# A change to a kernel

A Trainium2 kernel in Tile for eight cores. Each change is traced through the code before it is run; then its result is given, and at the end why.

## The inputs

From the reference program:

~~~python
kernel_name = 'mk_flamingo_gated_d1_seqx_r4_0c01fd'
~~~

The reference program's inputs, by name, type and shape, before any split over the cores:

~~~text
x: bfloat16 [16, 128, 256]
ctx_1024: bfloat16 [16, 128, 256]
g_xattn: bfloat16 [1]
g_ffn: bfloat16 [1]
L0_xattn_igate_w: bfloat16 [8, 768]
L0_xattn_igate_b: bfloat16 [8]
L0_xattn_fgate_w: bfloat16 [8, 768]
L0_xattn_fgate_b: bfloat16 [8]
L0_xattn_norm_w: bfloat16 [256]
L0_ffn_rw1: bfloat16 [256, 1024]
L0_ffn_rb1: bfloat16 [1024]
L0_ffn_rw2: bfloat16 [1024, 8]
L0_ffn_rb2: bfloat16 [8]
L0_ffn_ew1: bfloat16 [8, 256, 1024]
L0_ffn_eb1: bfloat16 [8, 1024]
L0_ffn_ew2: bfloat16 [8, 1024, 256]
L0_ffn_eb2: bfloat16 [8, 256]
~~~

## The kernel

This version passes the check below.

~~~python
import contextlib
import concourse.bass as bass
from concourse import mybir
from concourse.kernels.custom_comms.operand import get_peer_info
from concourse.libnrt import PhysicalAddress, logical_to_physical_core_id
F32 = mybir.dt.float32
BF16 = mybir.dt.bfloat16
F16 = mybir.dt.float16
I32 = mybir.dt.int32
U32 = mybir.dt.uint32
ALU = mybir.AluOpType
ACTF = mybir.ActivationFunctionType
AX = mybir.AxisListType
ENG = mybir.EngineType
CORES = ("core_a", "core_b", "hbm")
P = 128
NS = 512
ST = 128
NST = NS // ST
CAP = 1024.0
G = 40
def input_shard_spec():
    return {
        "x": (CORES, None, None),
        "ctx_1024": (CORES, None, None),
    }
def core(arm, logical):
    return PhysicalAddress.from_phys(logical_to_physical_core_id(logical, arm.node_id_4), node_id=arm.node_id_4)
def kernel(tc, ins, outs):
    nc = tc.nc
    out = outs[0]
    pid = nc.vector.partition_id()
    with (
        tc.sbuf_pool(name="const", bufs=1) as cp,
        tc.sbuf_pool(name="work", bufs=1) as wp,
        tc.sbuf_pool(name="hbuf", bufs=3) as hp,
        tc.psum_pool(name="psA", bufs=4) as pA,
        contextlib.ExitStack() as stack,
        tc.manual_schedule(engines={ENG.PE, ENG.Activation, ENG.DVE, ENG.Pool}),
    ):
        def bank(shape, dt=F32, name="pa"):
            return pA.tile(shape, dt, tag="a", name=name)
        xs = wp.tile([P, 2, 256], BF16, name="xs")
        cs = wp.tile([P, 2, 256], BF16, name="cs")
        nc.sync.dma_start(out=xs[:], in_=ins["x"].rearrange("b s c -> s b c"))
        nc.scalar.dma_start(out=cs[:], in_=ins["ctx_1024"].rearrange("b s c -> s b c"))
        gw = wp.tile([8, 2, 768], BF16, name="gw")
        nc.sync.dma_start(out=gw[:, 0, :], in_=ins["L0_xattn_igate_w"][:, :])
        nc.scalar.dma_start(out=gw[:, 1, :], in_=ins["L0_xattn_fgate_w"][:, :])
        brow = wp.tile([1, 160], BF16, name="brow")
        nc.vector.memset(brow[:], 0.0)
        wz = cp.tile([P, 512], BF16, name="wz")
        nc.vector.memset(wz[:], 0.0)
        ones = cp.tile([P, 256], BF16, name="ones")
        nc.vector.memset(ones[:], 1.0)
        nc.sync.dma_start(out=brow[0:1, 32:40], in_=ins["L0_xattn_igate_b"][:].unsqueeze(0))
        nc.scalar.dma_start(out=brow[0:1, 96:104], in_=ins["L0_xattn_fgate_b"][:].unsqueeze(0))
        nc.scalar.preload_act_table_set("natural_log_exp_and_others")
        eps = cp.tile([P, 1], F32, name="eps")
        nc.vector.memset(eps[:], 1e-5)
        one1 = cp.tile([P, 1], F32, name="one1")
        nc.vector.memset(one1[:], 1.0)
        epb = cp.tile([P, 1], F32, name="epb")
        nc.vector.memset(epb[:], 1e-6 * 1e-5 ** 0.5)
        onesf = cp.tile([P, P], F32, name="onesf")
        nc.vector.memset(onesf[:], 1.0)
        wT = wp.tile([P, 6, 160], BF16, name="wT")
        nc.vector.memset(wT[:], 0.0)
        ahl = wp.tile([P, P], BF16, name="ahl")
        nc.vector.memset(ahl[:], 0.0)
        mhl = wp.tile([P, P], BF16, name="mhl")
        nc.vector.memset(mhl[:], 0.0)
        rw1 = wp.tile([P, 2, 1024], BF16, name="rw1")
        nwg = wp.tile([P, 258], BF16, name="nwg")
        brows = wp.tile([P, P], BF16, name="brows")
        nc.vector.memset(brows[64:P, :], 0.0)
        rb2 = wp.tile([1, 8], BF16, name="rb2")
        rw2 = wp.tile([P, 8, 8], BF16, name="rw2")
        eb2 = wp.tile([8, 256], BF16, name="eb2")
        w1 = [wp.tile([P, 2, 1024], BF16, name=f"w1_{e}") for e in range(8)]
        w2 = [wp.tile([P, 8, 256], BF16, name=f"w2_{e}") for e in range(8)]
        def load_w(e):
            nc.sync.dma_start(out=w1[e][:], in_=ins["L0_ffn_ew1"][e].rearrange("(k p) h -> p k h", p=P))
            nc.sync.dma_start(out=w2[e][:], in_=ins["L0_ffn_ew2"][e].rearrange("(k p) c -> p k c", p=P))
        nc.sync.dma_start(out=rw1[:], in_=ins["L0_ffn_rw1"].rearrange("(k p) h -> p k h", p=P))
        nc.sync.dma_start(out=nwg[:, 256:257], in_=ins["g_xattn"][:].partition_broadcast(P))
        nc.sync.dma_start(out=nwg[:, 257:258], in_=ins["g_ffn"][:].partition_broadcast(P))
        nc.sync.dma_start(out=nwg[:, 0:256], in_=ins["L0_xattn_norm_w"][:].partition_broadcast(P))
        nc.sync.dma_start(out=brows[64:72, :], in_=ins["L0_ffn_rb1"][:].rearrange("(k p) -> k p", p=P))
        nc.sync.dma_start(out=brows[0:64, :], in_=ins["L0_ffn_eb1"].rearrange("e (k p) -> (e k) p", p=P))
        nc.sync.dma_start(out=rw2[:], in_=ins["L0_ffn_rw2"].rearrange("(k p) e -> p k e", p=P))
        load_w(0)
        nc.sync.dma_start(out=rb2[:], in_=ins["L0_ffn_rb2"][:].unsqueeze(0))
        nc.sync.dma_start(out=eb2[:], in_=ins["L0_ffn_eb2"][:, :])
        for e in range(1, 8):
            load_w(e)
        call = wp.tile([8, 8], BF16, name="call")
        every = [wp.tile([P, 8, 256], BF16, name=f"every{b}") for b in range(2)]
        cc = stack.enter_context(
            tc.collective(replica_groups=[list(range(8))], shared_outs=[call[:], every[0][:], every[1][:]], sems=3)
        )
        d0 = cp.tile([P, P], F32, name="d0")
        nc.gpsimd.iota(d0[:], [[1, P]], base=0, channel_multiplier=-1, allow_small_or_imprecise_dtypes=True)
        ident = cp.tile([P, P], BF16, name="ident")
        nc.vector.tensor_scalar(ident[:], d0[:], 0.0, None, ALU.is_equal)
        selv = cp.tile([P, 16], F32, name="selv")
        nc.gpsimd.iota(selv[:], [[-32, 2], [-1, 8]], base=0, channel_multiplier=1, allow_small_or_imprecise_dtypes=True)
        sel0 = cp.tile([P, 16], F32, name="sel0")
        nc.gpsimd.tensor_scalar(sel0[:], selv[:], 0.0, None, ALU.is_equal)
        sels = cp.tile([P, 16], F32, name="sels")
        nc.gpsimd.tensor_scalar(sels[:], selv[:], 64.0, None, ALU.is_equal)
        nc.gpsimd.tensor_tensor(sels[:], sels[:], sel0[:], ALU.add)
        sel = cp.tile([P, 16, P], BF16, name="sel")
        nc.gpsimd.tensor_copy(out=sel[:], in_=sels[:].unsqueeze(2).broadcast_to([P, 16, P]))
        sel5 = sel[:].rearrange("p (b c j) s -> p b c j s", b=2, c=2)
        vau = wp.tile([P, 2, 8, 33], BF16, name="vau")
        nc.gpsimd.memset(vau[:, :, :, 32:33], 1.0)
        vs = wp.tile([P, 2, 8], F32, name="vs")
        iota8 = cp.tile([P, 8], F32, name="iota8")
        nc.gpsimd.iota(iota8[:], [[1, 8]], base=0, channel_multiplier=0, allow_small_or_imprecise_dtypes=True)
        iota1 = cp.tile([P, 256], F16, name="iota1")
        nc.gpsimd.iota(iota1[:], [[1, 256]], base=1, channel_multiplier=0, allow_small_or_imprecise_dtypes=True)
        iotas = cp.tile([P, NS], F16, name="iotas")
        nc.gpsimd.iota(iotas[:], [[1, NS]], base=0, channel_multiplier=0, allow_small_or_imprecise_dtypes=True)
        tri = cp.tile([8, 8], F32, name="tri")
        nc.gpsimd.iota(tri[:], [[1, 8]], base=0, channel_multiplier=-1, allow_small_or_imprecise_dtypes=True)
        nc.gpsimd.tensor_scalar(tri[:], tri[:], 0.0, None, ALU.is_gt)
        trb = cp.tile([8, P], BF16, name="trb")
        slot = cp.tile([P, NST], F32, name="slot")
        nc.gpsimd.iota(slot[:], [[ST, NST]], base=0, channel_multiplier=1, allow_small_or_imprecise_dtypes=True)
        slot7 = cp.tile([P, 2], F32, name="slot7")
        nc.gpsimd.iota(slot7[:], [[P, 2]], base=0, channel_multiplier=1, allow_small_or_imprecise_dtypes=True)
        identf = cp.tile([P, P], F32, name="identf")
        nc.gpsimd.tensor_scalar(identf[:], d0[:], 0.0, None, ALU.is_equal)
        upper = cp.tile([P, P], BF16, name="upper")
        nc.gpsimd.tensor_scalar(upper[:], d0[:], 0.0, None, ALU.is_gt)
        mask = cp.tile([P, P], BF16, name="mask")
        st = {}
        def ln_stats(src, b, nm):
            if nm not in st:
                st[nm] = (
                    wp.tile([P, 2, 6], F32, name=f"st{nm}"),
                    wp.tile([P, 2, 2], F32, name=f"mv{nm}"),
                    wp.tile([P, 2], F32, name=f"rs{nm}"),
                )
            s_, mv, _ = st[nm]
            nc.vector.bn_stats(out=s_[:, b, :], in_=src[:, b, :])
            nc.vector.bn_aggr(out=mv[:, b, :], in_=s_[:, b, :])
        def ln_rstd(nm, bs=slice(0, 2)):
            _, mv, rs = st[nm]
            nc.scalar.activation(rs[:, bs], mv[:, bs, 1], ACTF.Ln, bias=eps[:])
            nc.scalar.activation(rs[:, bs], rs[:, bs], ACTF.Exp, scale=-0.5)
        def ln_apply(src, dst, b, nm, eng):
            _, mv, rs = st[nm]
            eng.tensor_scalar(dst[:, b, :], src[:, b, :], mv[:, b, 0:1], rs[:, b:b + 1], ALU.subtract, ALU.mult)
        with tc.psum_pool(name="psE", bufs=3) as pE, tc.psum_pool(name="psW", bufs=1) as pW:
            def small(shape, dt=F32, name="pe"):
                return pE.tile(shape, dt, tag="e", name=name)
            pwm = pW.tile([P, 512], F32, name="pwm")
            gates_ = []
            def warm(n, gate=None):
                for _ in range(n):
                    if gate is None:
                        nc.tensor.matmul(pwm[:], wz[:, 0:P], wz[:], start=True, stop=True)
                    else:
                        nc.tensor.matmul(pwm[0:1, :], gate[:], wz[:], start=True, stop=True)
            def gate():
                t = wp.tile([P, 1], BF16, name=f"gt{len(gates_)}")
                gates_.append(t)
                nc.vector.memset(t[:], 0.0)
                return t
            def tp(src, b, name):
                pt = small([P, 2, P], BF16, name=name)
                for c in range(2):
                    nc.tensor.transpose(pt[:, c, :], src[:, b, c * P:(c + 1) * P], ident[:])
                return pt
            cT = wp.tile([P, 2, 256], BF16, name="cT")
            qT = wp.tile([P, 2, 256], BF16, name="qT")
            q = wp.tile([P, 2, 256], BF16, name="q")
            xT = wp.tile([P, 2, 256], BF16, name="xT")
            warm(5)
            for b in range(2):
                ln_stats(xs, b, "1")
            ln_rstd("1")
            nc.vector.tensor_scalar(mask[:], d0[:], 0.0, -30000.0, ALU.is_lt, ALU.mult)
            for b in range(2):
                pt = tp(cs, b, "ptc")
                nc.vector.tensor_copy(out=cT[:, :, b * P:(b + 1) * P], in_=pt[:])
            pw = small([P, 6, 2, 8], BF16, name="pw")
            for j in range(6):
                for i in range(2):
                    nc.tensor.transpose(pw[:, j, i, :], gw[:, i, j * P:(j + 1) * P], ident[0:8, 0:8])
            nc.scalar.copy(wT[:, :, 32:160].rearrange("p j (g x) -> p j g x", x=64)[:, :, :, 0:8], pw[:])
            warm(3)
            pls = []
            def mask_mm():
                pl = bank([P, 2, 2, P], name="pl")
                nc.tensor.matmul(
                    pl[:].rearrange("p b c s -> p (b c) s"), ident[:],
                    mask[:].unsqueeze(1).broadcast_to([P, 4, P]), start=True, stop=False, skip_group_check=True,
                )
                pls.append(pl)
            mask_mm()
            for b in range(2):
                ln_apply(xs, q, b, "1", nc.vector)
            for b in range(2):
                pt = tp(q, b, "ptq")
                if b:
                    nc.scalar.copy(qT[:, :, b * P:(b + 1) * P], pt[:])
                else:
                    nc.vector.tensor_copy(out=qT[:, :, b * P:(b + 1) * P], in_=pt[:])
            for b in range(2):
                c3 = cs[:, b, :].rearrange("p (h d) -> p h d", d=32)
                nc.vector.tensor_reduce(vs[:, b, :], c3, AX.X, ALU.add)
            vw = wp.tile([P, 2, 8, 32], BF16, name="vw")
            nwt3 = nwg[:, 0:256].rearrange("p (h d) -> p h d", d=32)
            for b in range(2):
                c3 = cs[:, b, :].rearrange("p (h d) -> p h d", d=32)
                nc.vector.scalar_tensor_tensor(
                    vau[:, b, :, 0:32], vs[:, b, :].unsqueeze(2).broadcast_to([P, 8, 32]), -1.0 / 32, c3, ALU.mult, ALU.add
                )
                nc.gpsimd.tensor_tensor(vw[:, b], vau[:, b, :, 0:32], nwt3, ALU.mult)
            pg = small([P, P], name="pg")
            lst = [(brow[0:1, 32:160], ones[0:1, 0:P]), (brow[0:1, 0:P], ones[0:1, 0:P])]
            for j in (2, 3, 4, 5, 0, 1):
                for b in range(2):
                    lo = 32 - 32 * b
                    src = qT if j < 2 else cT
                    lst.append((wT[:, j, lo:lo + P], src[:, j % 2, b * P:(b + 1) * P]))
            for i, (l, r) in enumerate(lst):
                nc.tensor.matmul(pg[:], l, r, start=(i == 0), stop=(i == len(lst) - 1))
            fz = wp.tile([G, P], F32, name="fz")
            ab = wp.tile([G, P], F32, name="ab")
            ig = wp.tile([G, P], F32, name="ig")
            nc.scalar.activation(ab[:], pg[64:64 + G, :], ACTF.Abs)
            nc.scalar.activation(ab[:], ab[:], ACTF.Exp, scale=-1.0)
            nc.scalar.activation(ab[:], ab[:], ACTF.Ln, bias=one1[0:G, :])
            nc.vector.tensor_scalar(fz[:], pg[64:64 + G, :], 0.0, None, ALU.min)
            nc.vector.tensor_copy(out=ig[:], in_=pg[0:G, :])
            qk = []
            for j in range(4):
                pq = small([P, 2, 2, P], name="pq")
                for b in range(2):
                    for c in range(2):
                        nc.tensor.matmul(
                            pq[:, b, c, :],
                            cT[32 * j:32 * j + 32, c, b * P:(b + 1) * P],
                            qT[32 * j:32 * j + 32, c, b * P:(b + 1) * P],
                            start=True, stop=True,
                        )
                qs = wp.tile([P, 512], BF16, name=f"qk{j}")
                nc.scalar.activation(
                    qs[:], pq[:].rearrange("p b c s -> p (b c s)"), ACTF.Copy, scale=32.0 ** -0.5
                )
                qk.append(qs)
                if j < 3:
                    mask_mm()
            pb_ = small([P, 72], BF16, name="pbias")
            nc.tensor.transpose(pb_[:], brows[0:72, :], ident[0:72, 0:72])
            bcol = wp.tile([P, 72], F32, name="bcol")
            tg = wp.tile([P, 2], F32, name="tg")
            nc.scalar.activation(tg[:], nwg[:, 256:258], ACTF.Exp, scale=-2.0)
            lf = wp.tile([G, P], F32, name="lf")
            nc.vector.tensor_tensor(lf[:], fz[:], ab[:], ALU.subtract)
            F = wp.tile([G, P], F32, name="F")
            nc.vector.tensor_tensor_scan(F[:], onesf[0:G, :], lf[:], 0.0, ALU.mult, ALU.add)
            a = wp.tile([G, P], F32, name="a")
            nc.vector.tensor_tensor(a[:], ig[:], F[:], ALU.subtract)
            M = wp.tile([G, P], F32, name="M")
            nc.vector.tensor_tensor_scan(M[:], a[:], a[:], -3.0e38, ALU.max, ALU.max)
            nc.gpsimd.tensor_copy(out=ahl[0:G, :], in_=a[:])
            nc.gpsimd.tensor_tensor(ahl[64:64 + G, :], a[:], ahl[0:G, :], ALU.subtract)
            nc.vector.tensor_scalar(mhl[0:G, :], M[:], -1.0, None, ALU.mult)
            nc.vector.scalar_tensor_tensor(mhl[64:64 + G, :], M[:], -1.0, mhl[0:G, :], ALU.mult, ALU.subtract)
            mxd = wp.tile([G, P], F32, name="mxd")
            nc.vector.tensor_tensor(mxd[:], F[:], M[:], ALU.add)
            nc.vector.tensor_copy(out=bcol[:], in_=pb_[:])
            nc.gpsimd.tensor_scalar(tg[:], tg[:], 1.0, None, ALU.add)
            nc.vector.reciprocal(tg[:], tg[:])
            nc.gpsimd.tensor_scalar(tg[:], tg[:], 2.0, -1.0, ALU.mult, ALU.add)
            nc.vector.tensor_copy(out=trb[:], in_=tri[:, bass.ds(pid, 1)].broadcast_to([8, P]))
            for b in range(2):
                nc.gpsimd.memset(every[b][:], 0.0)
            eT7 = wp.tile([P, 2, 256], BF16, name="eT7")
            nc.gpsimd.memset(eT7[:], 0.0)
            eS = []
            for i in range(3):
                eS.append(wp.tile([P, 2, 256], BF16, name=f"eS{i}"))
                nc.gpsimd.memset(eS[i][:], 0.0)
            base = wp.tile([P, 9], F32, name="base")
            nc.gpsimd.memset(base[:, 0:1], 0.0)
            CT = []
            D = []
            for j in range(4):
                nc.tensor.matmul(pls[j][:], ahl[:], sel5[:, :, :, j, :], start=False, stop=False, skip_group_check=True)
                for b in range(2):
                    for c in range(2):
                        nc.tensor.matmul(
                            pls[j][:, b, c, :], sel5[:, b, c, j, :], mhl[:], start=False, stop=True, skip_group_check=True
                        )
                d = wp.tile([P, 512], BF16, name=f"D{j}")
                nc.scalar.activation(d[:], pls[j][:].rearrange("p b c s -> p (b c s)"), ACTF.Exp)
                D.append(d)
            for j in range(4):
                C = wp.tile([P, 2, 2, P], BF16, name=f"C{j}")
                nc.vector.tensor_tensor(C[:].rearrange("p b c s -> p (b c s)"), qk[j][:], D[j][:], ALU.mult)
                CT.append(C)
            pmx = small([P, G], name="pmx")
            nc.tensor.transpose(pmx[:], mxd[:], identf[0:G, 0:G])
            nx = wp.tile([P, 2, 8], F32, name="nx")
            for b in range(2):
                nc.scalar.activation(nx[:, b, :], pmx[:, 32 * b:32 * b + 8], ACTF.Exp, scale=-1.0)
            pcw = [bank([P, 8, 32], name="pcw") for b in range(2)]
            cv = [small([P, 8, 33], name="pc") for b in range(2)]
            for h in (0, 4, 1, 5, 2, 6, 3, 7):
                for b in range(2):
                    nc.tensor.matmul(cv[b][:, h, :], CT[h % 4][:, b, h // 4, :], vau[:, b, h, :], start=True, stop=True)
                    nc.tensor.matmul(pcw[b][:, h, :], CT[h % 4][:, b, h // 4, :], vw[:, b, h, :], start=True, stop=True)
            warm(7)
            nrm = wp.tile([P, 2, 8], F32, name="nrm")
            n2 = wp.tile([P, 2, 8], F32, name="n2")
            cw = wp.tile([P, 2, 8, 32], F32, name="cw")
            sq = wp.tile([P, 2, 8, 32], F32, name="sq")
            vr = wp.tile([P, 2, 8], F32, name="vr")
            x1 = wp.tile([P, 2, 256], F32, name="x1")
            xn = wp.tile([P, 2, 256], BF16, name="xn")
            def normalizer(b):
                nc.vector.scalar_tensor_tensor(nrm[:, b, :], cv[b][:, :, 32], -1.0, nx[:, b, :], ALU.mult, ALU.max)
                nc.vector.tensor_tensor(nrm[:, b, :], cv[b][:, :, 32], nrm[:, b, :], ALU.max)
            nc.scalar.activation(sq[:, 1], cv[1][:, :, 0:32], ACTF.Square)
            normalizer(0)
            nc.scalar.activation(sq[:, 0], cv[0][:, :, 0:32], ACTF.Square)
            normalizer(1)
            nc.scalar.activation(n2[:], nrm[:], ACTF.Square, bias=epb[:], scale=1e-5 ** 0.5)
            nc.scalar.activation(cw[:, 1], pcw[1][:], ACTF.Copy, scale=tg[:, 0:1])
            for b in (1, 0):
                nc.vector.tensor_reduce(vr[:, b, :], sq[:, b], AX.X, ALU.add)
            nc.vector.scalar_tensor_tensor(vr[:], vr[:], 1.0 / 32, n2[:], ALU.mult, ALU.add)
            nc.scalar.activation(vr[:], vr[:], ACTF.Ln)
            nc.scalar.activation(vr[:], vr[:], ACTF.Exp, scale=-0.5)
            warm(6, gate())
            nc.gpsimd.tensor_tensor(cw[:, 1], cw[:, 1], vr[:, 1, :].unsqueeze(2).broadcast_to([P, 8, 32]), ALU.mult)
            nc.gpsimd.tensor_tensor(x1[:, 1, :], cw[:, 1].rearrange("p h d -> p (h d)"), xs[:, 1, :], ALU.add)
            nc.vector.tensor_tensor(cw[:, 0], pcw[0][:], vr[:, 0, :].unsqueeze(2).broadcast_to([P, 8, 32]), ALU.mult)
            nc.vector.scalar_tensor_tensor(
                x1[:, 0, :], cw[:, 0].rearrange("p h d -> p (h d)"), tg[:, 0:1], xs[:, 0, :], ALU.mult, ALU.add
            )
            ln_stats(x1, 0, "2")
            ln_rstd("2", slice(0, 1))
            warm(4, gate())
            ln_stats(x1, 1, "2")
            ln_rstd("2", slice(1, 2))
            ln_apply(x1, xn, 0, "2", nc.vector)
            ln_apply(x1, xn, 1, "2", nc.vector)
            for b in range(2):
                pt = tp(xn, b, "ptx")
                if b:
                    nc.vector.tensor_copy(out=xT[:, :, b * P:(b + 1) * P], in_=pt[:])
                else:
                    nc.scalar.copy(xT[:, :, b * P:(b + 1) * P], pt[:])
            hr = wp.tile([P, 8, 256], BF16, name="hr")
            plg = [small([P, 8], name="plg") for b in range(2)]
            for b in range(2):
                nc.tensor.matmul(plg[b][:], ones[0:1, 0:P], rb2[:], start=True, stop=False)
            def logit(m):
                for b in range(2):
                    nc.tensor.matmul(plg[b][:], hr[:, m, b * P:(b + 1) * P], rw2[:, m, :], start=False, stop=(m == 7))
            for m in range(8):
                pr = bank([P, 256], name="pr")
                for k in range(2):
                    nc.tensor.matmul(pr[:], rw1[:, k, m * P:(m + 1) * P], xT[:, k, :], start=(k == 0), stop=(k == 1))
                if m % 2:
                    nc.vector.tensor_scalar(hr[:, m, :], pr[:], bcol[:, 64 + m:65 + m], 0.0, ALU.add, ALU.max)
                else:
                    nc.scalar.activation(hr[:, m, :], pr[:], ACTF.Relu, bias=bcol[:, 64 + m:65 + m])
                if m >= 4:
                    logit(m - 4)
            for m in range(4, 8):
                logit(m)
            warm(4)
            v8 = wp.tile([P, 2, 8], F32, name="v8")
            ix = wp.tile([P, 2, 8], U32, name="ix")
            for b in range(2):
                nc.vector.max(v8[:, b, :], plg[b][:])
            for b in range(2):
                nc.vector.max_index(ix[:, b, :], v8[:, b, :], plg[b][:])
            oh = wp.tile([P, 2, 2, 8], BF16, name="oh")
            nc.vector.tensor_tensor(
                oh[:],
                ix[:, :, 0:2].unsqueeze(3).broadcast_to([P, 2, 2, 8]),
                iota8[:].unsqueeze(1).unsqueeze(1).broadcast_to([P, 2, 2, 8]),
                ALU.is_equal,
            )
            mk = wp.tile([P, 2, 8], BF16, name="mk")
            nc.vector.tensor_tensor(mk[:], oh[:, :, 0, :], oh[:, :, 1, :], ALU.add)
            ppos = small([P, 3, 8], name="ppos")
            nc.tensor.matmul(ppos[:, 2, :], ones[:, 0:P], mk[:, 0, :], start=True, stop=False)
            nc.tensor.matmul(ppos[:, 2, :], ones[:, 0:P], mk[:, 1, :], start=False, stop=True)
            nc.tensor.matmul(ppos[:, 0, :], upper[:], mk[:, 0, :], start=True, stop=True)
            nc.tensor.matmul(ppos[:, 1, :], ones[:, 0:P], mk[:, 0, :], start=True, stop=False)
            nc.tensor.matmul(ppos[:, 1, :], upper[:], mk[:, 1, :], start=False, stop=True)
            meta = wp.tile([1, 8], I32, name="meta")
            nc.vector.tensor_scalar(meta[0:1, 0:8], ppos[0:1, 2, :], 1.0, None, ALU.max)
            posm = wp.tile([P, 2, 8], F32, name="posm")
            nc.vector.scalar_tensor_tensor(posm[:], ppos[:, 0:2, :], 1.0, mk[:], ALU.add, ALU.mult)
            cntm = wp.tile([1, 8], BF16, name="cntm")
            nc.vector.tensor_copy(out=cntm[:], in_=ppos[0:1, 2, :])
            nn = wp.tile([P, 8], F32, name="nn")
            nc.vector.tensor_copy(out=nn[:], in_=ppos[:, 2, :])
        inc_n = cc.remote_dma_broadcast_einops(call[:], cntm[:], remote_sem=cc.sems[2], repeat="R p f -> S (R p) f")
        with (
            tc.psum_pool(name="psX", bufs=2, reuse_waits="tile") as pX,
            tc.psum_pool(name="psO", bufs=1, reuse_waits="tile") as pO,
        ):
            poT = []
            for i in range(2):
                t = pO.tile([P, 2, 256], F32, name=f"po{i}")
                nc.tensor.matmul(t[:].rearrange("p c n -> p (c n)"), wz[:, 0:P], wz[:], start=True, stop=True)
                poT.append(t)
            def mkPe(e):
                Pe = hp.tile([P, 2, 256], BF16, name="Pe", tag="Pe")
                for b in range(2):
                    nc.vector.tensor_scalar(Pe[:, b, :], iota1[:], posm[:, b, e:e + 1], None, ALU.is_equal)
                return Pe
            Pes = {0: mkPe(0)}
            reason = "counts of 256 tokens per expert, made above"
            _, ns = nc.values_load_multi_w_load_instructions(
                meta[0:1, 0:8], engines=[ENG.PE, ENG.Activation, ENG.DVE], min_val=1, max_val=256,
                skip_runtime_bounds_check_because=reason,
            )
            rT = [nc.tensor.shape_register(e) for e in range(8)]
            rA = [nc.scalar.shape_register(e) for e in range(8)]
            rB = [nc.scalar.shape_register(8 + e) for e in range(8)]
            rV = [nc.vector.shape_register(e) for e in range(8)]
            rW = {e: nc.vector.shape_register(8 + e) for e in (2, 5)}
            for g4 in range(2):
                es = range(4 * g4, 4 * g4 + 4)
                nc.tensor.move_shape([rT[e] for e in es], [[(1, ns[e])] for e in es])
                nc.scalar.move_shape([rA[e] for e in es], [[(1, ns[e]), (256, 2)] for e in es])
                nc.scalar.move_shape([rB[e] for e in es], [[(1, ns[e])] for e in es])
                nc.vector.move_shape([rV[e] for e in es], [[(1, ns[e])] for e in es])
            eT = wp.tile([P, 2, NS + 256], BF16, name="eT")
            xes, hs = {}, {}
            def gather(e):
                px = pX.tile([P, 2, 256], F32, name="px", tag="x")
                for c in range(2):
                    for b in range(2):
                        nc.tensor.matmul(
                            px[:, c, :].shape_from_register(rT[e]),
                            xn[:, b, c * P:(c + 1) * P],
                            Pes[e][:, b, :].shape_from_register(rT[e]),
                            start=(b == 0), stop=(b == 1),
                        )
                xe = hp.tile([P, 2, 256], BF16, name="xe", tag="xe")
                nc.scalar.activation(xe[:].shape_from_register(rA[e]), px[:].shape_from_register(rA[e]), ACTF.Copy)
                xes[e] = xe
            def layer1(e):
                h = hp.tile([P, 8, 256], BF16, name="h", tag="h")
                hs[e] = h
                for m2 in range(4):
                    ph = bank([P, 2, 256], name="ph")
                    for mm in range(2):
                        m = 2 * m2 + mm
                        for k in range(2):
                            nc.tensor.matmul(
                                ph[:, mm, :].shape_from_register(rT[e]),
                                w1[e][:, k, m * P:(m + 1) * P],
                                xes[e][:, k, :].shape_from_register(rT[e]),
                                start=(k == 0), stop=(k == 1),
                            )
                    for mm in range(2):
                        m = 2 * m2 + mm
                        b_ = bcol[:, 8 * e + m:8 * e + m + 1]
                        if m2 % 2 == 0:
                            nc.vector.tensor_scalar(
                                h[:, m, :].shape_from_register(rV[e]), ph[:, mm, :].shape_from_register(rV[e]),
                                b_, 0.0, ALU.add, ALU.max,
                            )
                        else:
                            nc.scalar.activation(
                                h[:, m, :].shape_from_register(rB[e]), ph[:, mm, :].shape_from_register(rB[e]),
                                ACTF.Relu, bias=b_,
                            )
            def layer2(e):
                po = poT[e % 2]
                pos = [po[:, 0, :], po[:, 1, :]]
                if e >= 6:
                    pos[1] = bank([P, 256], name="po7")[:]
                if e == 6:
                    nc.tensor.matmul(pos[1], wz[:, 0:P], wz[:, 0:256], start=True, stop=True)
                for c in range(2):
                    for k in range(8):
                        nc.tensor.matmul(
                            pos[c].shape_from_register(rT[e]),
                            w2[e][:, k, c * P:(c + 1) * P],
                            hs[e][:, k, :].shape_from_register(rT[e]),
                            start=(k == 0), stop=(k == 7),
                        )
                if e == 7:
                    nc.scalar.activation(
                        eT7[:, 0, :].shape_from_register(rB[7]), pos[0].shape_from_register(rB[7]), ACTF.Copy
                    )
                    nc.vector.tensor_copy(
                        out=eT7[:, 1, :].shape_from_register(rV[7]), in_=pos[1].shape_from_register(rV[7])
                    )
                    return
                dst = eT[:, :, bass.ds(offs[e], 256)]
                if e == 6:
                    nc.scalar.copy(dst[:, 0, :], pos[0])
                    nc.vector.tensor_copy(out=dst[:, 1, :], in_=pos[1])
                    return
                t = eS[e % 3]
                if e in (2, 5):
                    nc.vector.tensor_copy(out=t[:].shape_from_register(rW[e]), in_=po[:].shape_from_register(rW[e]))
                else:
                    nc.scalar.activation(t[:].shape_from_register(rA[e]), po[:].shape_from_register(rA[e]), ACTF.Copy)
                pend.append((dst, t))
            pend = []
            def compact():
                for dst, t in pend:
                    nc.gpsimd.tensor_copy(out=dst, in_=t[:])
                pend.clear()
            inc = wp.tile([P, 8], F32, name="inc")
            off = wp.tile([P, 8], F32, name="off")
            g = wp.tile([P, 2, 8], F32, name="g")
            gp = wp.tile([P, 2, 2, 8], F32, name="gp")
            gj = wp.tile([P, 2, 2], F32, name="gj")
            offI = wp.tile([1, 8], I32, name="offI")
            offs = []
            pb = wp.tile([P, 2, 2], F32, name="pb")
            def offsets():
                nc.vector.tensor_tensor_scan(inc[:], onesf[:, 0:8], nn[:], 0.0, ALU.mult, ALU.add)
                nc.vector.tensor_tensor(pb[:, :, 1], v8[:, :, 1], v8[:, :, 0], ALU.subtract)
                nc.scalar.activation(pb[:, :, 1], pb[:, :, 1], ACTF.Exp)
                nc.vector.tensor_tensor(off[:], inc[:], nn[:], ALU.subtract)
                nc.vector.tensor_copy(out=offI[:], in_=off[0:1, :])
                nc.vector.scalar_tensor_tensor(
                    g[:], posm[:], -1.0, off[:].unsqueeze(1).broadcast_to([P, 2, 8]), ALU.add, ALU.add
                )
                nc.vector.memset(g[:, :, 7:8], 2.0 * NS)
                nc.vector.tensor_tensor(
                    ge[:], slot[:].unsqueeze(2).broadcast_to([P, NST, 8]), off[:].unsqueeze(1).broadcast_to([P, NST, 8]), ALU.is_ge
                )
                nc.vector.tensor_tensor(gp[:], oh[:], g[:].unsqueeze(2).broadcast_to([P, 2, 2, 8]), ALU.mult)
                nc.vector.tensor_scalar(pb[:, :, 0], pb[:, :, 1], 1.0, None, ALU.add)
                nc.vector.tensor_reduce(gj[:], gp[:], AX.X, ALU.add)
                nc.vector.reciprocal(pb[:, :, 0], pb[:, :, 0])
                nc.gpsimd.tensor_tensor(pb[:, :, 1], pb[:, :, 1], pb[:, :, 0], ALU.mult)
                nc.gpsimd.tensor_scalar(pb[:], pb[:], tg[:, 1:2], None, ALU.mult)
                nc.gpsimd.tensor_tensor(ohp[:], oh[:], pb[:].unsqueeze(3).broadcast_to([P, 2, 2, 8]), ALU.mult)
                nc.gpsimd.tensor_tensor(pd[:], ohp[:, :, 0, :], ohp[:, :, 1, :], ALU.add)
                nc.gpsimd.tensor_copy(out=pd7[:], in_=pd[:, :, 7])
            wd = wp.tile([P, 2, 8], BF16, name="wd")
            pd = wp.tile([P, 2, 8], F32, name="pd")
            pd7 = wp.tile([P, 2], BF16, name="pd7")
            ge = wp.tile([P, NST, 8], F32, name="ge")
            db = wp.tile([P, 8], F32, name="db")
            nb = wp.tile([P, NST], F32, name="nb")
            keep = wp.tile([P, NST], F32, name="keep")
            ohp = wp.tile([P, 2, 2, 8], F32, name="ohp")
            Gs = [[wp.tile([P, NS], BF16, name=f"G{b}{j}") for j in range(2)] for b in range(2)]
            def onehots(eng, b):
                for j in range(2):
                    eng.tensor_scalar(Gs[b][j][:], iotas[:], gj[:, b, j:j + 1], pb[:, b, j:j + 1], ALU.is_equal, ALU.mult)
            over = wp.tile([P, 2, 8], F32, name="over")
            def counts():
                pcn = pX.tile([P, 8], F32, tag="x", name="pcn")
                nc.tensor.matmul(pcn[:], trb[:], call[:], start=True, stop=True)
                nc.vector.scalar_tensor_tensor(
                    over[:], posm[:], -CAP, pcn[:].unsqueeze(1).broadcast_to([P, 2, 8]), ALU.add, ALU.add
                )
                nc.vector.tensor_tensor(base[:, 1:9], off[:], pcn[:], ALU.subtract)
                nc.vector.tensor_scalar(keep7[:], slot7[:], pcn[:, 7:8], CAP, ALU.add, ALU.is_lt)
            def weights():
                nc.gpsimd.tensor_tensor(db[:], base[:, 1:9], base[:, 0:8], ALU.subtract)
                nc.gpsimd.tensor_scalar(over[:], over[:], 0.5, None, ALU.is_lt)
                nc.gpsimd.tensor_tensor(wd[:], over[:], pd[:], ALU.mult)
                nc.gpsimd.tensor_tensor(ge[:], ge[:], db[:].unsqueeze(1).broadcast_to([P, NST, 8]), ALU.mult)
            def keeps():
                nc.vector.tensor_reduce(nb[:], ge[:], AX.X, ALU.add)
                nc.vector.scalar_tensor_tensor(keep[:], slot[:], -CAP, nb[:], ALU.add, ALU.is_lt)
            GT = wp.tile([ST, NST, 2, P], BF16, name="GT")
            wdT = wp.tile([8, 2, P], BF16, name="wdT")
            GT7 = wp.tile([P, 2, 2, P], BF16, name="GT7")
            keep7 = wp.tile([P, 2], F32, name="keep7")
            wsl7 = wp.tile([P, 2], F32, name="wsl7")
            def onehot_T7(ts):
                for t in ts:
                    pt = pX.tile([P, 2, P], BF16, tag="x", name="ppt7")
                    for b in range(2):
                        nc.tensor.transpose(pt[:, b, :], Pes[7][:, b, t * P:(t + 1) * P], ident[:])
                    if t:
                        nc.vector.tensor_copy(out=GT7[:, t], in_=pt[:])
                    else:
                        nc.scalar.copy(GT7[:, t], pt[:])
            def onehot_T(s):
                pt = pX.tile([ST, 2, P], F32, tag="x", name="ppt")
                for b in range(2):
                    for j in range(2):
                        nc.tensor.matmul(pt[:, b, :], Gs[b][j][:, s * ST:(s + 1) * ST], ident[:], start=(j == 0), stop=(j == 1))
                if s % 2:
                    nc.vector.tensor_copy(out=GT[:, s], in_=pt[:])
                else:
                    nc.scalar.copy(GT[:, s], pt[:])
            def slot_weights():
                pt = pX.tile([P, 2, P], BF16, tag="x", name="pwd")
                for b in range(2):
                    nc.tensor.transpose(pt[0:8, b, :], wd[:, b, :], ident[:])
                nc.vector.tensor_copy(out=wdT[:], in_=pt[0:8])
            def slot_weights7():
                ps = pX.tile([P, 8], F32, tag="x", name="pws")
                for t in range(2):
                    for b in range(2):
                        nc.tensor.matmul(
                            ps[:, t:t + 1], Pes[7][:, b, t * P:(t + 1) * P], pd7[:, b:b + 1],
                            start=(b == 0), stop=(b == 1),
                        )
                nc.vector.tensor_tensor(wsl7[:], ps[:, 0:2], keep7[:], ALU.mult)
            eo = wp.tile([ST, NST, 256], BF16, name="eo")
            y = wp.tile([P, 2, 256], BF16, name="y")
            eo7 = wp.tile([P, 2, 256], BF16, name="eo7")
            def scaled(dst, pt, w, dve):
                pf = pt if isinstance(pt, bass.AP) else pt[:]
                if dve:
                    nc.vector.tensor_scalar(dst, pf, w, None, ALU.mult)
                else:
                    nc.scalar.activation(dst, pf, ACTF.Copy, scale=w)
            def combine(s, bs=(0, 1)):
                for b in bs:
                    nc.tensor.matmul(py[b][:], GT[:, s, b, :], eo[:, s, :], start=False, stop=False)
            def turn(pt, src, s, n):
                for c in range(2):
                    if pt.dtype == F32:
                        nc.tensor.matmul(
                            pt[:, c * P:(c + 1) * P], src[:, c, s * n:(s + 1) * n], ident[:], start=True, stop=True
                        )
                    else:
                        nc.tensor.transpose(pt[:, c * P:(c + 1) * P], src[:, c, s * n:(s + 1) * n], ident[:])
            def split(s):
                if s == 3:
                    pet = poT[0][:, 0, :]
                else:
                    pet = bank([ST, 256], BF16, name="pet") if s == 2 else pX.tile([ST, 256], BF16, tag="x", name="pet")
                turn(pet, eT, s, ST)
                scaled(eo[:, s, :], pet, keep[0:ST, s:s + 1], s % 2 == 0)
            gather(0)
            Pes[1] = mkPe(1)
            for e in (6, 7):
                Pes[e] = wp.tile([P, 2, 256], BF16, name=f"Pe{e}")
                for b in range(2):
                    nc.gpsimd.tensor_scalar(Pes[e][:, b, :], iota1[:], posm[:, b, e:e + 1], None, ALU.is_equal)
            gather(1)
            Pes[2] = mkPe(2)
            layer1(0)
            nc.vector.move_shape([rW[e] for e in (2, 5)], [[(1, ns[e]), (256, 2)] for e in (2, 5)])
            offsets()
            reason = "the counts add up to 512"
            _, offs = nc.values_load_multi_w_load_instructions(
                offI[0:1, 0:6], engines=[ENG.Pool], min_val=0, max_val=NS, skip_runtime_bounds_check_because=reason
            )
            _, off6 = nc.values_load_multi_w_load_instructions(
                offI[0:1, 6:7], engines=[ENG.Activation, ENG.DVE], min_val=0, max_val=NS,
                skip_runtime_bounds_check_because=reason,
            )
            offs = list(offs) + list(off6)
            for e in range(8):
                if e + 2 < 8:
                    gather(e + 2)
                if e + 3 < 6:
                    Pes[e + 3] = mkPe(e + 3)
                if e + 1 < 8:
                    layer1(e + 1)
                if e == 1:
                    onehot_T7((0,))
                if e == 2:
                    cc.wait_inc(cc.sems[2], inc_n, acquire=[call[:]])
                    counts()
                    for b in range(2):
                        onehots(nc.vector, b)
                    weights()
                    onehot_T7((1,))
                if e == 4:
                    keeps()
                if e == 6:
                    slot_weights()
                for s in {3: (0,), 4: (1,), 5: (2,)}.get(e, ()):
                    onehot_T(s)
                if 3 <= e < 6:
                    nc.tensor.matmul(poT[e % 2][:].rearrange("p c n -> p (c n)"), wz[:, 0:P], wz[:], start=True, stop=True)
                layer2(e)
                compact()
                if e == 2:
                    slot_weights7()
                for s in {5: (3,)}.get(e, ()):
                    onehot_T(s)
            py = [bank([P, 256], name="py") for b in range(2)]
            for b in range(2):
                nc.tensor.matmul(py[b][:], wdT[:, b, :], eb2[:], start=True, stop=False)
            for s in range(NST):
                split(s)
            for t in range(2):
                pet = bank([P, 256], BF16, name="pet7") if t else pX.tile([P, 256], BF16, tag="x", name="pet7")
                turn(pet, eT7, t, P)
                scaled(eo7[:, t, :], pet, wsl7[:, t:t + 1], t == 0)
            for s in range(NST):
                combine(s)
            for b in range(2):
                for t in range(2):
                    nc.tensor.matmul(py[b][:], GT7[:, t, b, :], eo7[:, t, :], start=False, stop=(t == 1))
                nc.vector.tensor_tensor(y[:, b, :], py[b][:], x1[:, b, :], ALU.add)
        for arm in tc.SwitchCoreId([ENG.Pool], n=512):
            rank = arm.logical % 8
            to = core(arm, arm.logical - rank)
            for b in range(2):
                cc.remote_dma(
                    every[b][:, rank, :], y[:, b, :], remote_sem=cc.sems[b],
                    pid=to.pnc, routing_id=to.rid, dma_engine_mask=get_peer_info(arm.pa, to).peer_dma_mask,
                )
            if rank == 0:
                got = sum(get_peer_info(core(arm, arm.logical + r), to).peer_dma_mask.bit_count() for r in range(8))
                for b in range(2):
                    cc.wait_inc(cc.sems[b], got, acquire=[every[b][:]])
        for b in range(2):
            nc.sync.dma_start(out=out.rearrange("(r b) s c -> b s r c", b=2)[b], in_=every[b][:])
~~~

## The check

Each version is built for the chip and then run in the instruction-level simulator with its race detector on. The run must end, and the outputs must be finite and agree with the reference within bounds. A version can fail by a data race, a semaphore race, a deadlock, NaN or inf, wrong values, a read of memory that it has not written, or a refusal by the build. The simulator fills memory that was never written with NaN and refuses most reads of bytes that still belong to an earlier tile. Tile gives a tile its slot at its first write; tiles of one tag take their slots in the order in which the code first writes them, while other ready work may be reordered; a deadlock over slots is found when the kernel is built. The race detector takes semaphore waits and drains, with what follows from them, as order. Queue order serves between TensorE's matmuls and transposes, except in the row-tile case below; on another engine it does not order a compute instruction's write after an earlier compute instruction's read, whatever the distance. It also counts as data races, when nothing orders them, two engines on one PSUM bank and 32-partition quadrant, reads included; two matmuls from different row tiles of one tiling mode into one bank and quadrant; and two Pool instructions in which different Q7 cores both read or both write the same 16 partitions, the cores being counted from each operand's start partition. A wait on an engine's compute instruction covers its earlier compute instructions. Most reads of SBUF or PSUM bytes last written under another tensor's name are refused, padding included.

## Change 1, to the kernel above

~~~diff
--- before.py
+++ after.py
@@ -56,8 +56,6 @@
         nc.sync.dma_start(out=brow[0:1, 32:40], in_=ins["L0_xattn_igate_b"][:].unsqueeze(0))
         nc.scalar.dma_start(out=brow[0:1, 96:104], in_=ins["L0_xattn_fgate_b"][:].unsqueeze(0))
         nc.scalar.preload_act_table_set("natural_log_exp_and_others")
-        eps = cp.tile([P, 1], F32, name="eps")
-        nc.vector.memset(eps[:], 1e-5)
         one1 = cp.tile([P, 1], F32, name="one1")
         nc.vector.memset(one1[:], 1.0)
         epb = cp.tile([P, 1], F32, name="epb")
@@ -148,8 +146,7 @@
             nc.vector.bn_aggr(out=mv[:, b, :], in_=s_[:, b, :])
         def ln_rstd(nm, bs=slice(0, 2)):
             _, mv, rs = st[nm]
-            nc.scalar.activation(rs[:, bs], mv[:, bs, 1], ACTF.Ln, bias=eps[:])
-            nc.scalar.activation(rs[:, bs], rs[:, bs], ACTF.Exp, scale=-0.5)
+            nc.gpsimd.tensor_scalar(rs[:, bs], mv[:, bs, 1], 1e-5, -0.5, ALU.add, ALU.pow)
         def ln_apply(src, dst, b, nm, eng):
             _, mv, rs = st[nm]
             eng.tensor_scalar(dst[:, b, :], src[:, b, :], mv[:, b, 0:1], rs[:, b:b + 1], ALU.subtract, ALU.mult)
@@ -279,16 +276,6 @@
             nc.vector.reciprocal(tg[:], tg[:])
             nc.gpsimd.tensor_scalar(tg[:], tg[:], 2.0, -1.0, ALU.mult, ALU.add)
             nc.vector.tensor_copy(out=trb[:], in_=tri[:, bass.ds(pid, 1)].broadcast_to([8, P]))
-            for b in range(2):
-                nc.gpsimd.memset(every[b][:], 0.0)
-            eT7 = wp.tile([P, 2, 256], BF16, name="eT7")
-            nc.gpsimd.memset(eT7[:], 0.0)
-            eS = []
-            for i in range(3):
-                eS.append(wp.tile([P, 2, 256], BF16, name=f"eS{i}"))
-                nc.gpsimd.memset(eS[i][:], 0.0)
-            base = wp.tile([P, 9], F32, name="base")
-            nc.gpsimd.memset(base[:, 0:1], 0.0)
             CT = []
             D = []
             for j in range(4):
@@ -332,25 +319,24 @@
             nc.scalar.activation(sq[:, 0], cv[0][:, :, 0:32], ACTF.Square)
             normalizer(1)
             nc.scalar.activation(n2[:], nrm[:], ACTF.Square, bias=epb[:], scale=1e-5 ** 0.5)
-            nc.scalar.activation(cw[:, 1], pcw[1][:], ACTF.Copy, scale=tg[:, 0:1])
+            nc.scalar.copy(cw[:, 1], pcw[1][:])
             for b in (1, 0):
                 nc.vector.tensor_reduce(vr[:, b, :], sq[:, b], AX.X, ALU.add)
-            nc.vector.scalar_tensor_tensor(vr[:], vr[:], 1.0 / 32, n2[:], ALU.mult, ALU.add)
-            nc.scalar.activation(vr[:], vr[:], ACTF.Ln)
-            nc.scalar.activation(vr[:], vr[:], ACTF.Exp, scale=-0.5)
+            for b in (1, 0):
+                nc.vector.scalar_tensor_tensor(vr[:, b, :], vr[:, b, :], 1.0 / 32, n2[:, b, :], ALU.mult, ALU.add)
+            for b in (1, 0):
+                nc.gpsimd.tensor_scalar(vr[:, b, :], vr[:, b, :], -0.5, tg[:, 0:1], ALU.pow, ALU.mult)
             warm(6, gate())
             nc.gpsimd.tensor_tensor(cw[:, 1], cw[:, 1], vr[:, 1, :].unsqueeze(2).broadcast_to([P, 8, 32]), ALU.mult)
             nc.gpsimd.tensor_tensor(x1[:, 1, :], cw[:, 1].rearrange("p h d -> p (h d)"), xs[:, 1, :], ALU.add)
             nc.vector.tensor_tensor(cw[:, 0], pcw[0][:], vr[:, 0, :].unsqueeze(2).broadcast_to([P, 8, 32]), ALU.mult)
-            nc.vector.scalar_tensor_tensor(
-                x1[:, 0, :], cw[:, 0].rearrange("p h d -> p (h d)"), tg[:, 0:1], xs[:, 0, :], ALU.mult, ALU.add
-            )
+            nc.vector.tensor_tensor(x1[:, 0, :], cw[:, 0].rearrange("p h d -> p (h d)"), xs[:, 0, :], ALU.add)
             ln_stats(x1, 0, "2")
             ln_rstd("2", slice(0, 1))
             warm(4, gate())
+            ln_apply(x1, xn, 0, "2", nc.vector)
             ln_stats(x1, 1, "2")
             ln_rstd("2", slice(1, 2))
-            ln_apply(x1, xn, 0, "2", nc.vector)
             ln_apply(x1, xn, 1, "2", nc.vector)
             for b in range(2):
                 pt = tp(xn, b, "ptx")
@@ -358,6 +344,16 @@
                     nc.vector.tensor_copy(out=xT[:, :, b * P:(b + 1) * P], in_=pt[:])
                 else:
                     nc.scalar.copy(xT[:, :, b * P:(b + 1) * P], pt[:])
+            for b in range(2):
+                nc.gpsimd.memset(every[b][:], 0.0)
+            eT7 = wp.tile([P, 2, 256], BF16, name="eT7")
+            nc.gpsimd.memset(eT7[:], 0.0)
+            eS = []
+            for i in range(3):
+                eS.append(wp.tile([P, 2, 256], BF16, name=f"eS{i}"))
+                nc.gpsimd.memset(eS[i][:], 0.0)
+            base = wp.tile([P, 9], F32, name="base")
+            nc.gpsimd.memset(base[:, 0:1], 0.0)
             hr = wp.tile([P, 8, 256], BF16, name="hr")
             plg = [small([P, 8], name="plg") for b in range(2)]
             for b in range(2):
@@ -658,11 +654,7 @@
             _, offs = nc.values_load_multi_w_load_instructions(
                 offI[0:1, 0:6], engines=[ENG.Pool], min_val=0, max_val=NS, skip_runtime_bounds_check_because=reason
             )
-            _, off6 = nc.values_load_multi_w_load_instructions(
-                offI[0:1, 6:7], engines=[ENG.Activation, ENG.DVE], min_val=0, max_val=NS,
-                skip_runtime_bounds_check_because=reason,
-            )
-            offs = list(offs) + list(off6)
+            offs = list(offs)
             for e in range(8):
                 if e + 2 < 8:
                     gather(e + 2)
@@ -681,6 +673,11 @@
                     onehot_T7((1,))
                 if e == 4:
                     keeps()
+                    _, off6 = nc.values_load_multi_w_load_instructions(
+                        offI[0:1, 6:7], engines=[ENG.Activation, ENG.DVE], min_val=0, max_val=NS,
+                        skip_runtime_bounds_check_because=reason,
+                    )
+                    offs.extend(off6)
                 if e == 6:
                     slot_weights()
                 for s in {3: (0,), 4: (1,), 5: (2,)}.get(e, ()):
@@ -702,9 +699,9 @@
                 pet = bank([P, 256], BF16, name="pet7") if t else pX.tile([P, 256], BF16, tag="x", name="pet7")
                 turn(pet, eT7, t, P)
                 scaled(eo7[:, t, :], pet, wsl7[:, t:t + 1], t == 0)
-            for s in range(NST):
-                combine(s)
-            for b in range(2):
+            for b in range(2):
+                for s in range(NST):
+                    combine(s, (b,))
                 for t in range(2):
                     nc.tensor.matmul(py[b][:], GT7[:, t, b, :], eo7[:, t, :], start=False, stop=(t == 1))
                 nc.vector.tensor_tensor(y[:, b, :], py[b][:], x1[:, b, :], ALU.add)
~~~

### Trace

1. Hunks in order. (a) `eps` and its memset go. (b) `ln_rstd` becomes one Pool `tensor_scalar` with `ALU.add, ALU.pow`, from `mv[:, bs, 1]` into `rs[:, bs]`. (c) The Pool memsets of `every`, `eT7`, `eS` and `base[:, 0:1]` leave the place after `trb`. (d) `cw[:, 1]` becomes a plain ACT copy of `pcw[1]`; `vr` is finished per batch on DVE, then on Pool with pow and `tg[:, 0:1]`; `x1[:, 0, :]` becomes a DVE add; `ln_apply` of batch 0 moves before the batch 1 statistics. (e) The memsets reappear after the `xT` copies. (f) The register load of `offI[0:1, 6:7]` moves into the `e == 4` trip. (g) The final combine runs batch by batch on `py[b]`.

2. Does anything still read `eps`? The printed uses are the old bias in `ln_rstd`, now gone. `n2` uses `epb`, and `ab` uses `one1`. The name has no reader left.

3. Is the Pool arithmetic in `ln_rstd` legal and right? `nc.gpsimd.tensor_scalar(rs[:, bs], mv[:, bs, 1], 1e-5, -0.5, ALU.add, ALU.pow)` reads and writes SBUF float32 tiles, so the bar on Pool touching PSUM is not met. For `"1"`, `bs` is 0:2, input [P, 2] with step 2 and output [P, 2]. For `"2"` the shapes are [P, 1] on both sides. The value is (var + 1e-5)^-0.5, which equals the former exp(-0.5 ln(var + 1e-5)). Variance is not negative, so the base is positive and no NaN arises. The Trainium skill does not say which engines take pow; a positive base and float32 operands give no visible objection.

4. Who orders `mv` before Pool and `rs` before DVE? Both are tiles, and semaphores between accessors of a tile are generated. Does the program order form a cycle? For `"1"`: DVE runs bn_stats and bn_aggr for both batches, Pool takes `rs`, DVE makes `mask` from `d0`, and later `ln_apply` waits for Pool. Pool before that point has, beside the collective's opening, only constants that wait for at most earlier DVE work, and `d0` is ahead of them. No cycle.

5. For `"2"`: DVE writes `x1[:, 0]`, takes statistics 0, and Pool computes `rs[:, 0:1]`. On Pool this stands after `x1[:, 1]`, whose inputs are `cw[:, 1]` from ACT and `vr[:, 1]`. DVE then does the gate memset, waits for `rs[:, 0:1]` in `ln_apply(x1, xn, 0, ...)`, and goes on to statistics 1. Pool needs nothing from DVE after statistics 0 to produce `rs[:, 0:1]`, so the earlier `ln_apply` delays but cannot block. Writes of `rs[:, 1:2]` and `mv[:, 1, :]` use other bytes than the reads of batch 0.

6. Is the new algebra equal? Formerly batch 1 was `pcw*tg*vr + xs`, and batch 0 was `(pcw*vr)*tg + xs`. Now `vr` holds (mean square + n2)^-0.5 times tg: `nc.gpsimd.tensor_scalar(vr[:, b, :], vr[:, b, :], -0.5, tg[:, 0:1], ALU.pow, ALU.mult)`. The first scalar goes with pow and the second with mult. Then `cw[:, 1] = pcw[1]*vr[:, 1]` on Pool and `cw[:, 0] = pcw[0]*vr[:, 0]` on DVE, each added to `xs`. The gate is applied exactly once per batch. `tg` is last written by the Pool op with `2.0, -1.0`, well before; its accesses are tracked, and each core reads its own 16 partitions.

7. Does a PSUM bank gain a second engine? `pcw[1]` is read by ACT alone and `pcw[0]` by DVE alone, as separate `bank` tiles. Pool reads `cw[:, 1]` in SBUF. The DVE add of `x1[:, 0]` has both inputs in SBUF at partition 0. Nothing collides.

8. Do the moved memsets still precede their readers? `eT7` and `eS` are first written otherwise in `layer2`, after `gather`. `base[:, 0:1]` is first read in `weights()` at e = 2. The Python names exist before `layer2` runs. The register-shaped writes of `eS[0]` at e = 0 come after a Pool memset of the same tile, so that edge is generated, and `compact()` reads 256 columns that are either zero or written.

9. `every` needs more care: it is in `shared_outs`, and peers write core 0's copy. Formerly the memset stood before Pool's `x1[:, 1]`, which DVE waited for on the way to `cntm`; that wait covered the memsets. Now no Pool compute stands between the memsets and `inc_n`. What keeps a peer's write of `every[b][:, rank, :]` after core 0's memset? A peer sends only after `cc.wait_inc(cc.sems[2], inc_n, ...)`, hence after core 0's broadcast of `cntm`, and the memsets remain ahead of that broadcast in the code. Collectives also carry ready signals for which peers wait; where the one for `every` is placed is not printed.

10. Issue order is not completion, so the queue alone does not close step 9. Time is ample: routing matmuls, `max`, `max_index` and eight expert layers lie between. That is no proof of order, but the buffer is registered with the collective and the memset is a tracked access ahead of any send to it. A residue of doubt stays here. Core 0's own send is ordered through its tracked read of `y`, and the final output read by tracked accesses and by `acquire=[every[b][:]]`.

11. Is `offs` complete when used? After the first load it is a list of six, indices 0 to 5. Trips e = 0 to 5 use `offs[0..5]`. At e = 4 `offs.extend(off6)` makes seven, before `layer2(4)`, which uses index 4. At e = 6 `offs[6]` is present with ACT and DVE registers, the engines that write `dst[:, 0, :]` and `dst[:, 1, :]`. e = 7 returns earlier. `offI` has its own single slot and no later writer, and `reason` is unchanged. `offs` is rebound at kernel level, so the closure in `layer2` sees the new list.

12. Final loop: for b = 0, `combine(0..3, (0,))` adds to `py[0]`, then two `GT7` matmuls, the second with stop, then DVE reads `py[0]`. Meanwhile PE goes on with `py[1]`, another `bank` tile and so another bank. Each group started with `wdT` at `start=True`. All eight `eo`/`eo7` inputs are made in the earlier `split` and `turn` loops. The tag `"a"` order stays `py`, `py`, `pet`, `pet7`, four tiles for four slots.

13. Weighing: arithmetic, PSUM use, list indices and first reads all close. The riskiest new access is the later memset of `every` against peers' writes; the lines that carry it are the tile's listing in `shared_outs` and the `cc.wait_inc(cc.sems[2], inc_n, ...)` exchange after it. If that order were missing, the fault would be a data race. The forecast is a pass.

Verdict before the run: it passes the check (chance of passing: 77 in 100).

### Result

The version was refused by the build.

~~~text
AssertionError: tensor_scalar on nc.gpsimd: op0=add and op1=pow must each be one of bypass, add, subtract, mult, max, min, is_equal, is_gt, is_ge, is_le, is_lt, the Pool engine's TENSOR_SCALAR op set (neuron-cc: NCC_IXCG966 "Instruction engine check failed (Pool)"; a bit-vector op pair is a Vector-engine-only form there, NCC_IBIR766). not_equal and the bit-vector ops run on nc.vector.tensor_scalar; divide, pow, mod and abs_max on neither engine's tensor_scalar
~~~

## Trying a fix

The build refuses op0=add with op1=pow on nc.gpsimd: pow is outside the Pool set for TENSOR_SCALAR, and the message adds that nc.vector.tensor_scalar does not take it either. The line is the new `ln_rstd`, with `1e-5, -0.5, ALU.add, ALU.pow`; `ln_rstd("1")` calls it first. The same slip stands in the `vr` line, whose pair is pow and mult. Moving either line to DVE would meet the same bar. A repair has to supply (v + 1e-5)^-0.5 and v^-0.5 by other means. ACT's Ln and then Exp with scale -0.5 did both before, from the table set that is already preloaded. The restored Ln in `ln_rstd` reads its per-partition bias from `eps`, so `eps` and its memset return. For `vr` the power moves to ACT batch by batch, and Pool keeps the multiplication by `tg[:, 0:1]`.

~~~diff
--- before.py
+++ after.py
@@ -57,4 +57,6 @@
         nc.scalar.dma_start(out=brow[0:1, 96:104], in_=ins["L0_xattn_fgate_b"][:].unsqueeze(0))
         nc.scalar.preload_act_table_set("natural_log_exp_and_others")
+        eps = cp.tile([P, 1], F32, name="eps")
+        nc.vector.memset(eps[:], 1e-5)
         one1 = cp.tile([P, 1], F32, name="one1")
         nc.vector.memset(one1[:], 1.0)
@@ -147,5 +149,6 @@
         def ln_rstd(nm, bs=slice(0, 2)):
             _, mv, rs = st[nm]
-            nc.gpsimd.tensor_scalar(rs[:, bs], mv[:, bs, 1], 1e-5, -0.5, ALU.add, ALU.pow)
+            nc.scalar.activation(rs[:, bs], mv[:, bs, 1], ACTF.Ln, bias=eps[:])
+            nc.scalar.activation(rs[:, bs], rs[:, bs], ACTF.Exp, scale=-0.5)
         def ln_apply(src, dst, b, nm, eng):
             _, mv, rs = st[nm]
@@ -326,5 +329,7 @@
                 nc.vector.scalar_tensor_tensor(vr[:, b, :], vr[:, b, :], 1.0 / 32, n2[:, b, :], ALU.mult, ALU.add)
             for b in (1, 0):
-                nc.gpsimd.tensor_scalar(vr[:, b, :], vr[:, b, :], -0.5, tg[:, 0:1], ALU.pow, ALU.mult)
+                nc.scalar.activation(vr[:, b, :], vr[:, b, :], ACTF.Ln)
+                nc.scalar.activation(vr[:, b, :], vr[:, b, :], ACTF.Exp, scale=-0.5)
+                nc.gpsimd.tensor_scalar(vr[:, b, :], vr[:, b, :], tg[:, 0:1], None, ALU.mult)
             warm(6, gate())
             nc.gpsimd.tensor_tensor(cw[:, 1], cw[:, 1], vr[:, 1, :].unsqueeze(2).broadcast_to([P, 8, 32]), ALU.mult)
~~~

No pow is left, and the Pool form with `tg` matches the printed one on `pb`. The gate is still applied once per batch, and `eps` takes only its former space. The open risk is the later Pool memset of `every`: no DVE wait on Pool now stands between it and `cntm`, so its completion before the peers' writes rests on the collective's own ordering. A data race there may have been hidden by the refusal. Chance of passing: 62 in 100.

The patched version failed with a data race.

~~~text
concourse.bass_interp.WorkerRaceCondition: Worker process crashed during simulation: 1 (exit code 1)
Worker 1 raised bass_rust.RaceCondition: Multi-core race on every0_189: prior op issued by core 0, current op issued by core 7 (detected on core 0)
WRITE(every0_189) without proper synchronization with prior op WRITE(every0_189) which is core 0 Pool instruction #32, but this WRITE is only synchronized with core 0 Pool instructions through #31.
Prior Instruction I-528 :  PL Memset wait:S[DMAHOSTGEN0_88]>=16 out=[dt.bfloat16@every0_189_set:[[2048, 128], [1, 2048]]] mode=Const constant=0  update:S[Pool_88]++1 layer=timed_kernel
[cut]
~~~

### A second try, on top of the first

The first fault is gone: the build accepts the powers on ACT, and a second fault that the refusal hid now shows. It is the doubt of steps 9 and 10. Core 7's WRITE of `every0_189` is ordered after core 0's Pool instructions only through #31, while the Memset of `every[0]` is #32. A peer's send follows core 0's broadcast of `cntm`, whose DVE chain waited for Pool no later than `x1[:, 1]`, likely #31. Change 1 put the memsets behind that op, and Pool queue order is not completion. The message is cut after the prior instruction; `every[1]` has the same flaw. A repair must complete both memsets before `cntm`. Put back after `trb`, they precede the Pool op that DVE waits for. The other memsets are of local tiles and stay late.

~~~diff
--- before.py
+++ after.py
@@ -280,4 +280,6 @@
             nc.gpsimd.tensor_scalar(tg[:], tg[:], 2.0, -1.0, ALU.mult, ALU.add)
             nc.vector.tensor_copy(out=trb[:], in_=tri[:, bass.ds(pid, 1)].broadcast_to([8, P]))
+            for b in range(2):
+                nc.gpsimd.memset(every[b][:], 0.0)
             CT = []
             D = []
@@ -350,6 +352,4 @@
                 else:
                     nc.scalar.copy(xT[:, :, b * P:(b + 1) * P], pt[:])
-            for b in range(2):
-                nc.gpsimd.memset(every[b][:], 0.0)
             eT7 = wp.tile([P, 2, 256], BF16, name="eT7")
             nc.gpsimd.memset(eT7[:], 0.0)
~~~

DVE takes statistics of `x1[:, 1]` after a wait on Pool that covers both earlier memsets, and `xn`, the logits and `cntm` follow from it. The broadcast then carries that order to every peer's send. No space or count changes. What could still fail is another fault behind this race, such as the late `off6` load or the batch-wise combine, but each has tracked operands and separate banks. Chance of passing: 91 in 100.

The patched version passed the check.

The first try's run shows that the powers on ACT end the refusal, and the pass shows that the early memsets of `every[0]` and `every[1]`, moved together, end the race. The two memsets were not tried apart, and the patched version was not run on a chip. The patch cures both faults. It gives up the Pool power, the removal of `eps` and the later place for `every`. The second cause says "A repair must complete both memsets before `cntm`"; completion before the broadcast of `cntm` would do.

## Why change 1 failed

The deciding rule comes from the first message: both ops of a Pool `tensor_scalar` have to be in its listed set, and pow is accepted in `tensor_scalar` on neither Pool nor DVE. Before the change both inverse square roots were ACT `Ln` and `Exp`, which that rule does not touch.

The race shows a second rule. A peer's write into `every` is ordered after a local write only if the completion of that write is carried, through waits, to the peer's send. Local tracking of the tile and its listing in `shared_outs` did not supply this for the late memset. The placement after `trb` had supplied it through DVE's wait on the later Pool op.

On a chip. The build refuses this version, so no program exists and nothing reaches a chip.

The trace in hindsight. Step 3 went wrong: it took a positive base and float32 operands for enough, without a rule that Pool's `tensor_scalar` takes pow. Step 6 repeated this for the `vr` line, checking the order of the scalars but not whether Pool takes the ops. So step 13 was wrong to count the arithmetic as closed. The printed code gave a warning, not proof: no Pool `tensor_scalar` of the passing kernel uses pow. The closed list itself stands only in the message.

Step 9 saw that the old wait no longer covered the memsets, and step 10 that issue order is not completion. The race bears both out. Step 10 then leaned on the registered buffer and the tracked memset, and step 13 on the `shared_outs` listing and the exchange through `cc.sems[2]`. None of these made the peer wait for the memset to complete, though step 13 named the right kind of fault.

Step 9 also took `cc.wait_inc` for a wait. By default it only declares a count, and later accesses of `call` wait. A peer's send still comes after that count, because `counts()` reads `call` and `y` depends on it through `base` and `keep`. Step 12 miscounted: the `eo` and `eo7` inputs are six, four of `eo` and two of `eo7`, not eight. The patched version keeps the late `off6` load and the batch-wise combine, and passes with them.

To carry over. When a change moves arithmetic to another engine's `tensor_scalar`, check each ALU op against that engine's op set for that instruction form. When it moves the memset of a buffer that peers write, find the wait that carries the memset's completion to their sends; queue order and local tracking of the tile do not.
